# A change to a kernel

A Trainium2 kernel in Tile for eight cores. Each change is traced through the code before it is run; then its result is given, and at the end why.

## The inputs

From the reference program:

~~~python
kernel_name = 'mk_seq_preln_d1_jaxref_r8_15c86d'
~~~

The reference program's inputs, by name, type and shape, before any split over the cores:

~~~text
L0_attn_x: bfloat16 [32, 256, 128]
L0_attn_W_hg: bfloat16 [384, 128]
L0_attn_b_hg: bfloat16 [384]
L0_attn_W_out: bfloat16 [128, 192]
L0_attn_b_out: bfloat16 [128]
L0_attn_h0: bfloat16 [192]
L0_ffn_ln1_g: bfloat16 [128]
L0_ffn_ln1_b: bfloat16 [128]
L0_ffn_ln2_g: bfloat16 [128]
L0_ffn_ln2_b: bfloat16 [128]
L0_ffn_Wq: bfloat16 [128, 128]
L0_ffn_Wk: bfloat16 [128, 128]
L0_ffn_Wv: bfloat16 [128, 128]
L0_ffn_Wo: bfloat16 [128, 128]
L0_ffn_Wg: bfloat16 [128, 8]
L0_ffn_W1: bfloat16 [8, 128, 512]
L0_ffn_b1: bfloat16 [8, 512]
L0_ffn_W2: bfloat16 [8, 512, 128]
L0_ffn_b2: bfloat16 [8, 128]
~~~

## The kernel

This version passes the check below. Lines that stand in the diff are not repeated here, as marked.

~~~python
# ... lines 1 to 3 stand in the diff
F16 = mybir.dt.float16
BF = mybir.dt.bfloat16
U16 = mybir.dt.uint16
ACT = mybir.ActivationFunctionType
# ... lines 8 to 319 stand in the diff
~~~

## The check

Each version is built for the chip and then run in the instruction-level simulator with its race detector on. The run must end, and the outputs must be finite and agree with the reference within bounds. A version can fail by a data race, a semaphore race, a deadlock, NaN or inf, wrong values, a read of memory that it has not written, or a refusal by the build. The simulator fills memory that was never written with NaN and refuses most reads of bytes that still belong to an earlier tile. Tile gives a tile its slot at its first write; tiles of one tag take their slots in the order in which the code first writes them, while other ready work may be reordered; a deadlock over slots is found when the kernel is built.

## Change 1, to the kernel above

~~~diff
--- before.py
+++ after.py
@@ -1,3 +1,4 @@
+import heapq
 import math
 from concourse import mybir
 F32 = mybir.dt.float32
@@ -8,312 +9,394 @@
 ALU = mybir.AluOpType
 AX = mybir.AxisListType
 EPS = 1e-5
+NS = 4
+SC = 1.0 / math.sqrt(8.0)
 def input_shard_spec():
     return {"L0_attn_x": (("core_a", "core_b", "hbm"), None, None)}
+def weave(streams):
+    heap = [(t0, i, g) for i, (t0, g) in enumerate(streams)]
+    heapq.heapify(heap)
+    while heap:
+        t, i, g = heapq.heappop(heap)
+        try:
+            dt = next(g)
+        except StopIteration:
+            continue
+        heapq.heappush(heap, (t + dt, i, g))
 def kernel(tc, ins, outs):
     nc = tc.nc
     ins = {k: v[:] for k, v in ins.items()}
     x = ins["L0_attn_x"]
     out = outs[0][:]
-    NS = 4
+    V, S, G, T = nc.vector, nc.scalar, nc.gpsimd, nc.tensor
     with (
         tc.sbuf_pool(name="cst", bufs=1) as cst,
         tc.sbuf_pool(name="wk", bufs=2) as wk,
-        tc.sbuf_pool(name="pp", bufs=3) as pp,
+        tc.sbuf_pool(name="pp", bufs=4) as pp,
         tc.psum_pool(name="big", bufs=2) as big,
-        tc.psum_pool(name="sm", bufs=4) as sm,
+        tc.psum_pool(name="pa", bufs=2) as pa,
+        tc.psum_pool(name="pcp", bufs=1) as pcp,
+        tc.psum_pool(name="pst", bufs=1) as pst,
     ):
-        xs = []
-        for s in range(NS):
-            t = cst.tile([128, 2, 128], BF, name=f"x{s}")
-            nc.sync.dma_start(out=t[:], in_=x[s].rearrange("(p j) d -> p j d", j=2))
-            xs.append(t)
+        xs = [cst.tile([128, 2, 128], BF, name=f"x{s}") for s in range(NS)]
         whg = cst.tile([96, 4, 128], BF, name="whg")
-        nc.scalar.dma_start(out=whg[:], in_=ins["L0_attn_W_hg"].rearrange("(c p) d -> p c d", p=96))
         bhg = cst.tile([96, 4], BF, name="bhg")
         h0 = cst.tile([96, 2], BF, name="h0")
         wout = cst.tile([128, 192], BF, name="wout")
+        vecs = cst.tile([128, 4], BF, name="vecs")
+        wq4 = cst.tile([128, 4, 128], BF, name="wq4")
+        wg = cst.tile([128, 8], BF, name="wg")
+        w1 = cst.tile([128, 8, 512], BF, name="w1")
+        b1 = cst.tile([1, 4096], BF, name="b1")
+        b2 = cst.tile([8, 128], BF, name="b2")
+        w2 = cst.tile([128, 8, 4, 128], BF, name="w2")
+        woT = cst.tile([97, 2, 128], BF, name="woT")
+        nc.sync.dma_start(out=xs[0][:], in_=x[0].rearrange("(p j) d -> p j d", j=2))
+        nc.scalar.dma_start(out=whg[:], in_=ins["L0_attn_W_hg"].rearrange("(c p) d -> p c d", p=96))
         nc.scalar.dma_start(out=wout[:], in_=ins["L0_attn_W_out"])
+        S.preload_act_table(ACT.Exp)
         with nc.allow_non_contiguous_dma("tiny vectors"):
-            nc.scalar.dma_start(out=bhg[:], in_=ins["L0_attn_b_hg"].rearrange("(c p) -> p c", p=96))
-            nc.scalar.dma_start(out=h0[:], in_=ins["L0_attn_h0"].rearrange("(c p) -> p c", p=96))
-            vecs = cst.tile([128, 4], BF, name="vecs")
+            nc.sync.dma_start(out=bhg[:], in_=ins["L0_attn_b_hg"].rearrange("(c p) -> p c", p=96))
+            nc.sync.dma_start(out=h0[:], in_=ins["L0_attn_h0"].rearrange("(c p) -> p c", p=96))
+            nc.sync.dma_start(out=woT[96:97, 1, :], in_=ins["L0_attn_b_out"].unsqueeze(0))
+            for s in range(1, NS):
+                nc.sync.dma_start(out=xs[s][:], in_=x[s].rearrange("(p j) d -> p j d", j=2))
             for i, n in enumerate(["L0_ffn_ln1_g", "L0_ffn_ln1_b", "L0_ffn_ln2_g", "L0_ffn_ln2_b"]):
-                nc.gpsimd.dma_start(out=vecs[:, i : i + 1], in_=ins[n].unsqueeze(1))
-        wq4 = cst.tile([128, 4, 128], BF, name="wq4")
+                nc.sync.dma_start(out=vecs[:, i : i + 1], in_=ins[n].unsqueeze(1))
         for i, n in enumerate("qkvo"):
             nc.sync.dma_start(out=wq4[:, i, :], in_=ins["L0_ffn_W" + n])
-        wg = cst.tile([128, 8], BF, name="wg")
+        nc.sync.dma_start(out=w1[:], in_=ins["L0_ffn_W1"].rearrange("e d f -> d e f"))
+        nc.sync.dma_start(out=b1[:], in_=ins["L0_ffn_b1"].rearrange("e f -> (e f)").unsqueeze(0))
         nc.sync.dma_start(out=wg[:], in_=ins["L0_ffn_Wg"])
-        w1 = cst.tile([128, 8, 512], BF, name="w1")
-        nc.sync.dma_start(out=w1[:], in_=ins["L0_ffn_W1"].rearrange("e d f -> d e f"))
-        b1 = cst.tile([1, 4096], BF, name="b1")
-        nc.sync.dma_start(out=b1[:], in_=ins["L0_ffn_b1"].rearrange("e f -> (e f)").unsqueeze(0))
-        b2 = cst.tile([8, 128], BF, name="b2")
         nc.sync.dma_start(out=b2[:], in_=ins["L0_ffn_b2"])
-        w2 = cst.tile([128, 8, 4, 128], BF, name="w2")
         nc.sync.dma_start(out=w2[:], in_=ins["L0_ffn_W2"].rearrange("e (p c) d -> p e c d", c=4))
+        nhalf = cst.tile([128, 2], F32, name="nhalf")
+        G.memset(nhalf[:], -0.5)
+        mq = cst.tile([96, 1], F32, name="mq")
+        G.memset(mq[:], -0.25)
         idf = cst.tile([128, 128], F32, name="idf")
-        nc.gpsimd.memset(idf[:], 0.0)
-        nc.gpsimd.affine_select(out=idf[:], in_=idf[:], compare_op=ALU.not_equal, fill=1.0, base=0,
-                                pattern=[[-1, 128]], channel_multiplier=1)
+        G.memset(idf[:], 0.0)
+        G.affine_select(out=idf[:], in_=idf[:], compare_op=ALU.not_equal, fill=1.0, base=0,
+                        pattern=[[-1, 128]], channel_multiplier=1)
         ident = cst.tile([128, 128], F16, name="ident")
-        nc.gpsimd.tensor_copy(ident[:], idf[:])
+        G.tensor_copy(ident[:], idf[:])
         identb = cst.tile([128, 128], BF, name="identb")
-        nc.gpsimd.tensor_copy(identb[:], idf[:])
-        nhalf = cst.tile([128, 4], F32, name="nhalf")
-        nc.gpsimd.memset(nhalf[:], -0.5)
+        G.tensor_copy(identb[:], idf[:])
+        n1 = [cst.tile([128, 2, 128], F16, name=f"n1_{i}") for i in range(NS)]
+        n2 = [cst.tile([128, 2, 128], F32, name=f"n2_{i}") for i in range(NS)]
+        vaug = [cst.tile([128, 2, 16, 9], F16, name=f"vaug{i}") for i in range(NS)]
+        hs = [cst.tile([97, 2, 256], F16, name=f"hs{i}") for i in range(NS)]
+        qk = [cst.tile([128, 2, 256], F16, name=f"qk{i}") for i in range(NS)]
+        qm = [cst.tile([128, 4, 256], F16, name=f"qm{i}") for i in range(NS)]
+        x1s = [cst.tile([128, 2, 128], F32, name=f"x1_{i}") for i in range(NS)]
+        x2s = [cst.tile([128, 2, 128], F32, name=f"x2_{i}") for i in range(NS)]
+        mTs = [cst.tile([128, 2, 128], F16, name=f"mT{i}") for i in range(NS)]
+        wts = [cst.tile([128, 2, 8], F32, name=f"wts{i}") for i in range(NS)]
+        acs = [cst.tile([128, 2, 128], F32, name=f"ac{i}") for i in range(NS)]
+        vecf = cst.tile([128, 4], F32, name="vecf")
         hm = cst.tile([128, 4], F32, name="hm")
-        nc.vector.reduce_sum(hm[:], idf[:].rearrange("p (r j d) -> p j r d", r=4, j=4), axis=AX.XY)
-        iota8 = cst.tile([128, 8], F32, name="iota8")
-        nc.gpsimd.iota(iota8[:], pattern=[[1, 8]], base=0, channel_multiplier=0, allow_small_or_imprecise_dtypes=True)
+        iota8 = cst.tile([128, 2, 8], F32, name="iota8")
         e127 = cst.tile([1, 128], F16, name="e127")
-        nc.gpsimd.memset(e127[:], 0.0)
-        nc.gpsimd.memset(e127[:, 127:128], 1.0)
-        vecf = cst.tile([128, 4], F32, name="vecf")
-        nc.vector.tensor_copy(vecf[:], vecs[:])
-        n1 = [cst.tile([128, 2, 128], F16, name=f"n1_{i}") for i in range(NS)]
-        n2 = [cst.tile([128, 2, 128], F16, name=f"n2_{i}") for i in range(NS)]
-        for t in n1 + n2:
-            nc.gpsimd.memset(t[:, :, 127:128], 1.0)
-        vaug = [cst.tile([128, 2, 16, 9], F16, name=f"vaug{i}") for i in range(NS)]
-        for t in vaug:
-            nc.gpsimd.memset(t[:, :, :, 8:9], 1.0)
-        hs = [cst.tile([97, 2, 256], F16, name=f"hs{i}") for i in range(NS)]
-        for t in hs:
-            nc.gpsimd.memset(t[96:97, :, :], 1.0)
+        A = cst.tile([128, 128], F16, name="A")
+        A32 = cst.tile([128, 128], F32, name="A32")
+        wg32 = cst.tile([128, 8], F32, name="wg32")
+        w1f = cst.tile([128, 8, 4, 128], F16, name="w1f")
+        wgf = cst.tile([128, 8], F32, name="wgf")
         whc = cst.tile([96, 4, 128], F16, name="whc")
-        for c in range(4):
-            nc.vector.tensor_scalar(whc[:, c, 0:127], whg[:, c, 0:127], whg[:, c, 127:128], 2.0 if c < 2 else 1.0,
-                                    ALU.subtract, ALU.mult)
-        nc.vector.tensor_scalar(whc[:, 0:2, 127], bhg[:, 0:2], 2.0, None, ALU.mult)
-        nc.vector.tensor_copy(whc[:, 2:4, 127], bhg[:, 2:4])
         whT = cst.tile([128, 4, 96], F16, name="whT")
-        pt = sm.tile([128, 4, 96], F16, name="pt", tag="sm")
-        for c in range(4):
-            nc.tensor.transpose(pt[:, c, :], whc[:, c, :], ident[0:96, 0:96])
-        nc.scalar.copy(whT[:], pt[:])
-        woT = cst.tile([97, 2, 128], BF, name="woT")
-        pt2 = sm.tile([96, 2, 128], BF, name="pt2", tag="sm")
-        for c in range(2):
-            nc.tensor.transpose(pt2[:, c, :], wout[:, 96 * c : 96 * c + 96], identb[:])
-        nc.vector.tensor_scalar(woT[0:96], pt2[:], 0.25, None, ALU.mult)
-        nc.gpsimd.memset(woT[96:97, 0, :], 0.0)
-        nc.gpsimd.dma_start(out=woT[96:97, 1, :], in_=ins["L0_attn_b_out"].unsqueeze(0))
-        th0 = cst.tile([96, 2], F32, name="th0")
-        nc.scalar.activation(th0[:], h0[:], ACT.Tanh, scale=0.5)
         h0s = cst.tile([96, 2], F32, name="h0s")
-        nc.vector.scalar_tensor_tensor(h0s[:], h0[:], 2.0, th0[:], ALU.mult, ALU.max)
-        nc.vector.tensor_scalar(h0s[:], h0s[:], 1.0, 2.0, ALU.add, ALU.mult)
+        yo = cst.tile([128, NS, 256], BF, name="yo")
+        every = cst.tile([128, NS, 8, 256], BF, name="every")
+        def cp(eng, o, i):
+            if eng is S:
+                S.copy(o, i)
+            else:
+                eng.tensor_copy(o, i)
+        def prep_gru():
+            G.memset(n1[0][:, :, 127:128], 1.0)
+            yield 2.5
+            for c in (2, 3, 0, 1):
+                V.tensor_scalar(whc[:, c, 0:127], whg[:, c, 0:127], whg[:, c, 127:128], 2.0 if c < 2 else 1.0,
+                                ALU.subtract, ALU.mult)
+            V.tensor_copy(whc[:, 2:4, 127], bhg[:, 2:4])
+            V.tensor_scalar(whc[:, 0:2, 127], bhg[:, 0:2], 2.0, 1.0, ALU.mult, ALU.add)
+            yield 1.0
+            pt = pa.tile([128, 4, 96], F16, name="pt", tag="pa")
+            for c in range(4):
+                T.transpose(pt[:, c, :], whc[:, c, :], ident[0:96, 0:96])
+            S.copy(whT[:], pt[:])
+            yield 0.5
+            pt2 = pst.tile([96, 2, 128], BF, name="pt2", tag="pst")
+            for c in range(2):
+                T.transpose(pt2[:, c, :], wout[:, 96 * c : 96 * c + 96], identb[:])
+            S.mul(woT[0:96], pt2[:], 0.25)
+            G.memset(woT[96:97, 0, :], 0.0)
+            yield 0.5
+            th0 = cst.tile([96, 2], F32, name="th0")
+            S.activation(th0[:], h0[:], ACT.Tanh, scale=0.5)
+            V.scalar_tensor_tensor(h0s[:], h0[:], 2.0, th0[:], ALU.mult, ALU.max)
+            V.tensor_scalar(h0s[:], h0s[:], 1.0, 2.0, ALU.add, ALU.mult)
+            for t in hs:
+                G.memset(t[96:97, :, :], 1.0)
+            yield 0.5
+            V.reduce_sum(hm[:], idf[:].rearrange("p (r j d) -> p j r d", r=4, j=4), axis=AX.XY)
+            V.tensor_copy(vecf[:], vecs[:])
+            for t in n1[1:] + n2:
+                G.memset(t[:, :, 127:128], 1.0)
+            for t in vaug:
+                G.memset(t[:, :, :, 8:9], 1.0)
+        def prep_moe():
+            G.iota(iota8[:], pattern=[[0, 2], [1, 8]], base=0, channel_multiplier=0, allow_small_or_imprecise_dtypes=True)
+            G.memset(e127[:], 0.0)
+            G.memset(e127[:, 127:128], 1.0)
+            um = cst.tile([128, 128], F32, name="um")
+            G.affine_select(out=um[:], in_=idf[:], compare_op=ALU.not_equal, fill=-1.0, base=-127,
+                            pattern=[[0, 128]], channel_multiplier=1)
+            V.tensor_scalar(A32[:], um[:], vecf[:, 2:3], None, ALU.mult)
+            V.tensor_copy(A32[:, 127:128], vecf[:, 3:4])
+            G.tensor_copy(A[:], A32[:])
+            G.tensor_copy(wg32[:], wg[:])
+            yield 2.0
+            pw = pst.tile([128, 8], F32, name="pwg", tag="pst")
+            T.matmul(pw[:], lhsT=A32[:], rhs=wg32[:], start=True, stop=True)
+            V.tensor_copy(wgf[:], pw[:])
+            yield 1.0
+            for e in range(8):
+                pw = pst.tile([128, 512], F32, name="pw", tag="pst")
+                T.matmul(pw[:], lhsT=A[:], rhs=w1[:, e, :], start=True, stop=False)
+                T.matmul(pw[:], lhsT=e127[:], rhs=b1[:, 512 * e : 512 * e + 512], start=False, stop=True)
+                cp(S if e < 6 else V, w1f[:, e].rearrange("d c p -> d p c"), pw[:].rearrange("d (p c) -> d p c", c=4))
+                yield 0.7
         def stats(src, name):
             st = wk.tile([128, 2, 6], F32, name=f"st{name}")
             mv = wk.tile([128, 2, 2], F32, name=f"mv{name}")
             for j in range(2):
-                nc.vector.bn_stats(st[:, j, :], src[:, j, :])
-            for j in range(2):
-                nc.vector.bn_aggr(mv[:, j, :], st[:, j, :])
+                V.bn_stats(st[:, j, :], src[:, j, :])
+            for j in range(2):
+                V.bn_aggr(mv[:, j, :], st[:, j, :])
             return mv
-        x1s, x2s, res, qm, kT = [], [], [], [], []
-        for s in range(NS):
+        def front(s):
+            ev = S if s < 2 else V
             mv = stats(xs[s], "a")
             rs = wk.tile([128, 2], F32, name="rsa")
-            nc.gpsimd.tensor_scalar(rs[:], mv[:, :, 1], EPS, None, ALU.add)
-            nc.gpsimd.tensor_tensor(rs[:], rs[:], nhalf[:, 0:2], ALU.pow)
-            for j in range(2):
-                nc.vector.tensor_scalar(n1[s][:, j, 0:127], xs[s][:, j, 0:127], mv[:, j, 0:1], rs[:, j : j + 1],
-                                        ALU.subtract, ALU.mult)
-            pn = sm.tile([128, 2, 128], F16, name="pn", tag="sm")
-            for j in range(2):
-                nc.tensor.transpose(pn[:, j, :], n1[s][:, j, :], ident[:])
+            V.tensor_scalar(rs[:], mv[:, :, 1], EPS, None, ALU.add)
+            G.tensor_tensor(rs[:], rs[:], nhalf[:], ALU.pow)
+            yield 1.6
+            for j in range(2):
+                V.tensor_scalar(n1[s][:, j, 0:127], xs[s][:, j, 0:127], mv[:, j, 0:1], rs[:, j : j + 1],
+                                ALU.subtract, ALU.mult)
+            yield 0.5
+            pn = pa.tile([128, 2, 128], F16, name="pn", tag="pa")
+            for j in range(2):
+                T.transpose(pn[:, j, :], n1[s][:, j, :], ident[:])
             nT = wk.tile([128, 128, 2], F16, name="nT")
-            nc.vector.tensor_copy(nT[:].rearrange("d p j -> d j p"), pn[:])
-            hg = big.tile([96, 4, 256], F32, name="hg", tag="big")
-            for c in (2, 3, 0, 1):
-                nc.tensor.matmul(hg[:, c, :], lhsT=whT[:, c, :], rhs=nT[:].rearrange("d p j -> d (p j)"), start=True, stop=True)
+            cp(ev, nT[:].rearrange("d p j -> d j p"), pn[:])
+            yield 0.9
+            nTf = nT[:].rearrange("d p j -> d (p j)")
+            hgg = pa.tile([96, 2, 256], F32, name="hgg", tag="pa")
+            for c in range(2):
+                T.matmul(hgg[:, c, :], lhsT=whT[:, 2 + c, :], rhs=nTf, start=True, stop=True)
             tg = wk.tile([96, 2, 256], F16, name="tg")
-            nc.scalar.activation(tg[:], hg[:, 2:4, :], ACT.Tanh, scale=0.5)
+            S.activation(tg[:], hgg[:], ACT.Tanh, scale=0.5)
+            hgh = pa.tile([96, 2, 256], F32, name="hgh", tag="pa")
+            for c in range(2):
+                T.matmul(hgh[:, c, :], lhsT=whT[:, c, :], rhs=nTf, start=True, stop=True)
             th = wk.tile([96, 2, 256], F16, name="th")
-            nc.scalar.activation(th[:], hg[:, 0:2, :], ACT.Tanh, scale=0.25)
+            S.activation(th[:], hgh[:], ACT.Tanh, scale=0.25, bias=mq[:])
+            yield 1.2
+            z2 = wk.tile([96, 2, 256], F16, name="z2")
+            V.tensor_scalar(z2[:], tg[:], 1.0, None, ALU.add)
             ca = wk.tile([96, 2, 256], F16, name="ca")
-            nc.vector.tensor_scalar(ca[:], tg[:], -0.5, 0.5, ALU.mult, ALU.add)
-            z2 = wk.tile([96, 2, 256], F16, name="z2")
-            nc.vector.tensor_scalar(z2[:], tg[:], 1.0, None, ALU.add)
+            V.tensor_scalar(ca[:], tg[:], -0.5, 0.5, ALU.mult, ALU.add)
+            yield 0.4
             u = wk.tile([96, 2, 256], F16, name="u")
-            nc.vector.tensor_tensor(u[:], hg[:, 0:2, :], th[:], ALU.max)
+            V.scalar_tensor_tensor(u[:], th[:], 1.0, hgh[:], ALU.add, ALU.max)
+            yield 0.7
             cb = wk.tile([96, 2, 256], F16, name="cb")
-            nc.vector.scalar_tensor_tensor(cb[:], u[:], 1.0, z2[:], ALU.add, ALU.mult)
+            V.tensor_mul(cb[:], u[:], z2[:])
+            yield 0.4
             for c in range(2):
-                nc.vector.tensor_tensor_scan(hs[s][0:96, c, :], ca[:, c, :], cb[:, c, :], h0s[:, c : c + 1], ALU.mult, ALU.add)
-            py = sm.tile([128, 2, 128], F32, name="py", tag="sm")
-            for j in range(2):
-                nc.tensor.matmul(py[:, j, :], lhsT=hs[s][:, 0, j::2], rhs=woT[:, 0, :], start=True, stop=False)
-                nc.tensor.matmul(py[:, j, :], lhsT=hs[s][:, 1, j::2], rhs=woT[:, 1, :], start=False, stop=True)
-            x1 = cst.tile([128, 2, 128], F32, name=f"x1_{s}")
-            nc.vector.tensor_add(x1[:], py[:], xs[s][:])
-            x1s.append(x1)
+                V.tensor_tensor_scan(hs[s][0:96, c, :], ca[:, c, :], cb[:, c, :], h0s[:, c : c + 1], ALU.mult, ALU.add)
+                yield 0.65
+            py = pa.tile([128, 2, 128], F32, name="py", tag="pa")
+            for j in range(2):
+                T.matmul(py[:, j, :], lhsT=hs[s][:, 0, j::2], rhs=woT[:, 0, :], start=True, stop=False)
+                T.matmul(py[:, j, :], lhsT=hs[s][:, 1, j::2], rhs=woT[:, 1, :], start=False, stop=True)
+            x1 = x1s[s]
+            V.tensor_add(x1[:], py[:], xs[s][:])
+            yield 0.9
             mv = stats(x1, "b")
-            r = wk.tile([128, 4], F32, name="rb")
-            nc.gpsimd.tensor_scalar(r[:, 0:2], mv[:, :, 1], EPS, None, ALU.add)
-            nc.gpsimd.tensor_scalar(r[:, 2:4], mv[:, :, 1], 1.0 + EPS, EPS * EPS, ALU.mult, ALU.add)
-            nc.gpsimd.tensor_tensor(r[:], r[:], nhalf[:], ALU.pow)
+            r2 = wk.tile([128, 2], F32, name="r2")
+            V.tensor_scalar(r2[:], mv[:, :, 1], 1.0 + EPS, EPS * EPS, ALU.mult, ALU.add)
+            G.tensor_tensor(r2[:], r2[:], nhalf[:], ALU.pow)
+            yield 1.6
             nh = wk.tile([128, 2, 128], F16, name="nh")
             for j in range(2):
-                nc.vector.tensor_scalar(nh[:, j, :], x1[:, j, :], mv[:, j, 0:1], r[:, 2 + j : 3 + j], ALU.subtract, ALU.mult)
-            x2 = cst.tile([128, 2, 128], F32, name=f"x2_{s}")
-            for j in range(2):
-                nc.gpsimd.tensor_scalar(x2[:, j, :], x1[:, j, :], mv[:, j, 0:1], r[:, j : j + 1], ALU.subtract, ALU.mult)
-            x2s.append(x2)
-            ph = sm.tile([128, 2, 128], F16, name="ph", tag="sm")
-            for j in range(2):
-                nc.tensor.transpose(ph[:, j, :], nh[:, j, :], ident[:])
+                V.tensor_scalar(nh[:, j, :], x1[:, j, :], mv[:, j, 0:1], r2[:, j : j + 1], ALU.subtract, ALU.mult)
+            yield 0.5
+            ph = pa.tile([128, 2, 128], F16, name="ph", tag="pa")
+            for j in range(2):
+                T.transpose(ph[:, j, :], nh[:, j, :], ident[:])
             hT = wk.tile([128, 2, 128], F16, name="hT")
-            nc.vector.tensor_scalar(hT[:], ph[:], vecf[:, 0:1], vecf[:, 1:2], ALU.mult, ALU.add)
+            V.tensor_scalar(hT[:], ph[:], vecf[:, 0:1], vecf[:, 1:2], ALU.mult, ALU.add)
+            yield 0.8
             hTf = hT[:].rearrange("d j p -> d (j p)")
-            pq = sm.tile([128, 2, 256], F32, name="pq", tag="sm")
-            nc.tensor.matmul(pq[:, 0, :], lhsT=wq4[:, 0, :], rhs=hTf, start=True, stop=True)
-            nc.tensor.matmul(pq[:, 1, :], lhsT=wq4[:, 1, :], rhs=hTf, start=True, stop=True)
-            qT = wk.tile([128, 256], F16, name="qT")
-            nc.vector.tensor_copy(qT[:], pq[:, 0, :])
-            qms = cst.tile([128, 4, 256], F16, name=f"qm{s}")
+            pq = pa.tile([128, 2, 256], F32, name="pq", tag="pa")
+            T.matmul(pq[:, 0, :], lhsT=wq4[:, 0, :], rhs=hTf, start=True, stop=True)
+            T.matmul(pq[:, 1, :], lhsT=wq4[:, 1, :], rhs=hTf, start=True, stop=True)
+            cp(ev, qk[s][:], pq[:])
+            yield 1.0
             for j in range(4):
-                nc.vector.tensor_scalar(qms[:, j, :], qT[:], hm[:, j : j + 1], None, ALU.mult)
-            qm.append(qms)
-            ks = wk.tile([128, 1], F32, name="ks")
-            nc.vector.reduce_sum(ks[:], pq[:, 1, :], axis=AX.X)
-            nc.vector.tensor_scalar(ks[:], ks[:], 1.0 / 256, None, ALU.mult)
-            kTt = cst.tile([128, 256], F16, name=f"kT{s}")
-            nc.vector.tensor_scalar(kTt[:], pq[:, 1, :], ks[:], None, ALU.subtract)
-            kT.append(kTt)
-            pv = sm.tile([128, 2, 128], F32, name="pv", tag="sm")
-            for j in range(2):
-                nc.tensor.matmul(pv[:, j, :], lhsT=hT[:, j, :], rhs=wq4[:, 2, :], start=True, stop=True)
-            nc.vector.tensor_copy(vaug[s][:, :, :, 0:8], pv[:].rearrange("p j (h d) -> p j h d", d=8))
-        A = cst.tile([128, 128], F16, name="A")
-        um = cst.tile([128, 128], F32, name="um")
-        nc.gpsimd.affine_select(out=um[:], in_=idf[:], compare_op=ALU.not_equal, fill=-1.0, base=-127,
-                                pattern=[[0, 128]], channel_multiplier=1)
-        nc.vector.tensor_scalar(A[:], um[:], vecf[:, 2:3], None, ALU.mult)
-        nc.vector.tensor_copy(A[:, 127:128], vecf[:, 3:4])
-        w1f = cst.tile([128, 8, 4, 128], F16, name="w1f")
-        for e in range(8):
-            pw = sm.tile([128, 512], F32, name="pw", tag="sm")
-            nc.tensor.matmul(pw[:], lhsT=A[:], rhs=w1[:, e, :], start=True, stop=False)
-            nc.tensor.matmul(pw[:], lhsT=e127[:], rhs=b1[:, 512 * e : 512 * e + 512], start=False, stop=True)
-            nc.vector.tensor_copy(w1f[:, e].rearrange("d c p -> d p c"), pw[:].rearrange("d (p c) -> d p c", c=4))
-        wgf = cst.tile([128, 8], F16, name="wgf")
-        pw = sm.tile([128, 8], F32, name="pwg", tag="sm")
-        nc.tensor.matmul(pw[:], lhsT=A[:], rhs=wg[:], start=True, stop=True)
-        nc.vector.tensor_copy(wgf[:], pw[:])
-        SC = 1.0 / math.sqrt(8.0)
-        acc, n2T, wts = [], [], []
-        for s in range(NS):
-            pc = sm.tile([128, 2, 16, 9], F32, name="pc", tag="sm")
+                V.tensor_scalar(qm[s][:, j, :], qk[s][:, 0, :], hm[:, j : j + 1], None, ALU.mult)
+            pv = pa.tile([128, 2, 128], F32, name="pv", tag="pa")
+            for j in range(2):
+                T.matmul(pv[:, j, :], lhsT=hT[:, j, :], rhs=wq4[:, 2, :], start=True, stop=True)
+            cp(ev, vaug[s][:, :, :, 0:8], pv[:].rearrange("p j (h d) -> p j h d", d=8))
+            yield 0.9
+            r1 = wk.tile([128, 2], F32, name="r1")
+            G.tensor_scalar(r1[:], mv[:, :, 1], EPS, None, ALU.add)
+            G.tensor_tensor(r1[:], r1[:], nhalf[:], ALU.pow)
+            for j in range(2):
+                G.tensor_scalar(x2s[s][:, j, :], x1[:, j, :], mv[:, j, 0:1], r1[:, j : j + 1], ALU.subtract, ALU.mult)
+        pcs = {}
+        def attn(s):
+            pc = pcp.tile([128, 2, 16, 9], F32, name="pc", tag="pcp")
+            pcs[s] = pc
+            pend = None
+            def pvmm(heads, p):
+                for i, h in enumerate(heads):
+                    for qt in range(2):
+                        for kt in range(2):
+                            T.matmul(pc[:, qt, h, :], lhsT=p[:, i, kt, 128 * qt : 128 * qt + 128],
+                                     rhs=vaug[s][:, kt, h, :], start=(kt == 0), stop=(kt == 1))
             for hp in range(8):
                 sc = big.tile([128, 2, 2, 256], F32, name="sc", tag="big")
-                heads = [(hp % 4) + 4 * (2 * (hp // 4)), (hp % 4) + 4 * (2 * (hp // 4) + 1)]
+                heads = [(hp % 4) + 8 * (hp // 4), (hp % 4) + 8 * (hp // 4) + 4]
                 for i, h in enumerate(heads):
                     r, j = h // 4, h % 4
                     for kt in range(2):
-                        nc.tensor.matmul(sc[:, i, kt, :], lhsT=kT[s][32 * r : 32 * r + 32, 128 * kt : 128 * kt + 128],
-                                         rhs=qm[s][32 * r : 32 * r + 32, j, :], start=True, stop=True)
+                        T.matmul(sc[:, i, kt, :], lhsT=qk[s][32 * r : 32 * r + 32, 1, 128 * kt : 128 * kt + 128],
+                                 rhs=qm[s][32 * r : 32 * r + 32, j, :], start=True, stop=True)
                 p = pp.tile([128, 2, 2, 256], BF, name="p")
-                nc.scalar.activation(p[:], sc[:], ACT.Exp, scale=SC)
-                for i, h in enumerate(heads):
-                    for qt in range(2):
-                        for kt in range(2):
-                            nc.tensor.matmul(pc[:, qt, h, :], lhsT=p[:, i, kt, 128 * qt : 128 * qt + 128],
-                                             rhs=vaug[s][:, kt, h, :], start=(kt == 0), stop=(kt == 1))
+                S.activation(p[:], sc[:], ACT.Exp, scale=SC)
+                if pend is not None:
+                    pvmm(*pend)
+                pend = (heads, p)
+                yield 0.92
+            pvmm(*pend)
+        def post(s):
+            pc = pcs[s]
             rec = wk.tile([128, 2, 16], F32, name="rec")
-            nc.vector.reciprocal(rec[:], pc[:, :, :, 8])
+            V.reciprocal(rec[:], pc[:, :, :, 8])
             cx = wk.tile([128, 2, 16, 8], F16, name="cx")
-            nc.vector.tensor_tensor(cx[:], pc[:, :, :, 0:8], rec[:].unsqueeze(3).to_broadcast([128, 2, 16, 8]), ALU.mult)
-            pcT = sm.tile([128, 2, 128], F16, name="pcT", tag="sm")
-            for j in range(2):
-                nc.tensor.transpose(pcT[:, j, :], cx[:, j].rearrange("p h d -> p (h d)"), ident[:])
+            V.tensor_tensor(cx[:], pc[:, :, :, 0:8], rec[:].unsqueeze(3).to_broadcast([128, 2, 16, 8]), ALU.mult)
+            yield 1.0
+            pcT = pst.tile([128, 2, 128], F16, name="pcT", tag="pst")
+            for j in range(2):
+                T.transpose(pcT[:, j, :], cx[:, j].rearrange("p h d -> p (h d)"), ident[:])
             cT = wk.tile([128, 2, 128], F16, name="cT")
-            nc.vector.tensor_copy(cT[:], pcT[:])
-            po = sm.tile([128, 2, 128], F32, name="po", tag="sm")
-            for j in range(2):
-                nc.tensor.matmul(po[:, j, :], lhsT=cT[:, j, :], rhs=wq4[:, 3, :], start=True, stop=True)
+            V.tensor_copy(cT[:], pcT[:])
+            yield 0.7
+            po = pst.tile([128, 2, 128], F32, name="po", tag="pst")
+            for j in range(2):
+                T.matmul(po[:, j, :], lhsT=cT[:, j, :], rhs=wq4[:, 3, :], start=True, stop=True)
             x3 = wk.tile([128, 2, 128], F32, name="x3")
-            nc.vector.tensor_add(x3[:], po[:], x2s[s][:])
+            V.tensor_add(x3[:], po[:], x2s[s][:])
+            yield 0.8
             mv = stats(x3, "c")
             rs = wk.tile([128, 2], F32, name="rsc")
-            nc.gpsimd.tensor_scalar(rs[:], mv[:, :, 1], EPS, None, ALU.add)
-            nc.gpsimd.tensor_tensor(rs[:], rs[:], nhalf[:, 0:2], ALU.pow)
-            for j in range(2):
-                nc.vector.tensor_scalar(n2[s][:, j, 0:127], x3[:, j, 0:127], mv[:, j, 0:1], rs[:, j : j + 1],
-                                        ALU.subtract, ALU.mult)
-            pm = sm.tile([128, 2, 128], F16, name="pm", tag="sm")
-            for j in range(2):
-                nc.tensor.transpose(pm[:, j, :], n2[s][:, j, :], ident[:])
-            mT = cst.tile([128, 2, 128], F16, name=f"mT{s}")
-            nc.vector.tensor_copy(mT[:], pm[:])
-            n2T.append(mT)
-            pl = sm.tile([128, 2, 8], F32, name="pl", tag="sm")
-            for j in range(2):
-                nc.tensor.matmul(pl[:, j, :], lhsT=mT[:, j, :], rhs=wgf[:], start=True, stop=True)
+            V.tensor_scalar(rs[:], mv[:, :, 1], EPS, None, ALU.add)
+            G.tensor_tensor(rs[:], rs[:], nhalf[:], ALU.pow)
+            yield 1.6
+            for j in range(2):
+                V.tensor_scalar(n2[s][:, j, 0:127], x3[:, j, 0:127], mv[:, j, 0:1], rs[:, j : j + 1],
+                                ALU.subtract, ALU.mult)
+            G.tensor_tensor(acs[s][:], x3[:], x1s[s][:], ALU.add)
+            yield 0.5
+            pm = pst.tile([128, 2, 128], F32, name="pm", tag="pst")
+            for j in range(2):
+                T.transpose(pm[:, j, :], n2[s][:, j, :], idf[:])
+            n2T = wk.tile([128, 2, 128], F32, name="n2T")
+            V.tensor_copy(n2T[:], pm[:])
+            G.tensor_copy(mTs[s][:], n2T[:])
+            yield 1.0
+            pl = pst.tile([128, 2, 8], F32, name="pl", tag="pst")
+            for j in range(2):
+                T.matmul(pl[:, j, :], lhsT=n2T[:, j, :], rhs=wgf[:], start=True, stop=True)
             lg = wk.tile([128, 2, 8], F32, name="lg")
-            nc.vector.tensor_copy(lg[:], pl[:])
+            V.tensor_copy(lg[:], pl[:])
+            yield 0.6
             mx = wk.tile([128, 2, 8], F32, name="mx")
             ix = wk.tile([128, 2, 8], U16, name="ix")
             for j in range(2):
-                nc.vector.max(mx[:, j, :], lg[:, j, :])
-                nc.vector.max_index(ix[:, j, :], mx[:, j, :], lg[:, j, :])
+                V.max(mx[:, j, :], lg[:, j, :])
+            for j in range(2):
+                V.max_index(ix[:, j, :], mx[:, j, :], lg[:, j, :])
+            dl = wk.tile([128, 2], F32, name="dl")
+            V.tensor_sub(dl[:], mx[:, :, 0], mx[:, :, 1])
+            tw = wk.tile([128, 2], F32, name="tw")
+            S.activation(tw[:], dl[:], ACT.Tanh, scale=0.5)
             ixf = wk.tile([128, 2, 2], F32, name="ixf")
-            nc.vector.tensor_copy(ixf[:], ix[:, :, 0:2])
-            dl = wk.tile([128, 2], F32, name="dl")
-            nc.vector.tensor_sub(dl[:], mx[:, :, 0], mx[:, :, 1])
-            tw = wk.tile([128, 2], F32, name="tw")
-            nc.scalar.activation(tw[:], dl[:], ACT.Tanh, scale=0.5)
+            V.tensor_copy(ixf[:], ix[:, :, 0:2])
+            m1 = wk.tile([128, 2, 8], F32, name="m1")
+            m2 = wk.tile([128, 2, 8], F32, name="m2")
+            V.tensor_tensor(m1[:], iota8[:], ixf[:, :, 0:1].to_broadcast([128, 2, 8]), ALU.is_equal)
+            V.tensor_tensor(m2[:], iota8[:], ixf[:, :, 1:2].to_broadcast([128, 2, 8]), ALU.is_equal)
+            yield 0.8
             w12 = wk.tile([128, 2, 2], F32, name="w12")
-            nc.vector.tensor_scalar(w12[:, :, 0], tw[:], 0.5, 0.5, ALU.mult, ALU.add)
-            nc.vector.tensor_scalar(w12[:, :, 1], tw[:], -0.5, 0.5, ALU.mult, ALU.add)
-            w = cst.tile([128, 2, 8], F32, name=f"wts{s}")
-            wb = wk.tile([128, 8], F32, name="wb")
-            for j in range(2):
-                nc.vector.tensor_scalar(wb[:], iota8[:], ixf[:, j, 0:1], w12[:, j, 0:1], ALU.is_equal, ALU.mult)
-                nc.vector.tensor_scalar(w[:, j, :], iota8[:], ixf[:, j, 1:2], w12[:, j, 1:2], ALU.is_equal, ALU.mult)
-                nc.vector.tensor_add(w[:, j, :], w[:, j, :], wb[:])
-            wts.append(w)
+            V.tensor_scalar(w12[:, :, 0], tw[:], 0.5, 0.5, ALU.mult, ALU.add)
+            V.tensor_scalar(w12[:, :, 1], tw[:], -0.5, 0.5, ALU.mult, ALU.add)
+            V.tensor_mul(m1[:], m1[:], w12[:, :, 0:1].to_broadcast([128, 2, 8]))
+            V.tensor_mul(m2[:], m2[:], w12[:, :, 1:2].to_broadcast([128, 2, 8]))
+            V.tensor_add(wts[s][:], m1[:], m2[:])
             wh = wk.tile([128, 2, 8], F16, name="wh")
-            nc.vector.tensor_copy(wh[:], w[:])
-            pwt = sm.tile([8, 2, 128], F16, name="pwt", tag="sm")
-            for j in range(2):
-                nc.tensor.transpose(pwt[:, j, :], wh[:, j, :], ident[:])
+            V.tensor_copy(wh[:], wts[s][:])
+            yield 0.8
+            pwt = pst.tile([8, 2, 128], F16, name="pwt", tag="pst")
+            for j in range(2):
+                T.transpose(pwt[:, j, :], wh[:, j, :], ident[:])
             wT = wk.tile([8, 2, 128], F16, name="wT")
-            nc.vector.tensor_copy(wT[:], pwt[:])
-            pb = sm.tile([128, 2, 128], F32, name="pb", tag="sm")
-            for j in range(2):
-                nc.tensor.matmul(pb[:, j, :], lhsT=wT[:, j, :], rhs=b2[:], start=True, stop=True)
-            ac = cst.tile([128, 2, 128], F32, name=f"ac{s}")
-            nc.gpsimd.tensor_tensor(ac[:], x3[:], x1s[s][:], ALU.add)
-            nc.vector.tensor_add(ac[:], pb[:], ac[:])
-            acc.append(ac)
-        yo = cst.tile([128, NS, 256], BF, name="yo")
-        every = cst.tile([128, NS, 8, 256], BF, name="every")
-        for s in range(NS):
-            ac = acc[s]
+            V.tensor_copy(wT[:], pwt[:])
+            yield 0.6
+            pb = pst.tile([128, 2, 128], F32, name="pb", tag="pst")
+            for j in range(2):
+                T.matmul(pb[:, j, :], lhsT=wT[:, j, :], rhs=b2[:], start=True, stop=True)
+            V.tensor_add(acs[s][:], pb[:], acs[s][:])
+        def moe(s):
+            ac = acs[s]
+            pend = None
+            def second(e, h1):
+                y2 = pa.tile([128, 2, 128], F32, name="y2", tag="pa")
+                for j in range(2):
+                    for c in range(4):
+                        T.matmul(y2[:, j, :], lhsT=h1[:, c, 128 * j : 128 * j + 128], rhs=w2[:, e, c, :],
+                                 start=(c == 0), stop=(c == 3))
+                for j in range(2):
+                    dst = yo[:, s, 128 * j : 128 * j + 128] if e == 7 else ac[:, j, :]
+                    V.scalar_tensor_tensor(dst, y2[:, j, :], wts[s][:, j, e : e + 1], ac[:, j, :], ALU.mult, ALU.add)
             for e in range(8):
                 ph1 = big.tile([128, 4, 256], F32, name="ph1", tag="big")
                 for c in range(4):
-                    nc.tensor.matmul(ph1[:, c, :], lhsT=w1f[:, e, c, :], rhs=n2T[s][:].rearrange("d j p -> d (j p)"),
-                                     start=True, stop=True)
+                    T.matmul(ph1[:, c, :], lhsT=w1f[:, e, c, :], rhs=mTs[s][:].rearrange("d j p -> d (j p)"),
+                             start=True, stop=True)
                 h1 = pp.tile([128, 4, 256], F16, name="h1")
-                nc.scalar.activation(h1[:], ph1[:], ACT.Gelu_apprx_tanh)
-                y2 = sm.tile([128, 2, 128], F32, name="y2", tag="sm")
-                for j in range(2):
-                    for c in range(4):
-                        nc.tensor.matmul(y2[:, j, :], lhsT=h1[:, c, 128 * j : 128 * j + 128], rhs=w2[:, e, c, :],
-                                         start=(c == 0), stop=(c == 3))
-                for j in range(2):
-                    dst = yo[:, s, 128 * j : 128 * j + 128] if e == 7 else ac[:, j, :]
-                    nc.vector.scalar_tensor_tensor(dst, y2[:, j, :], wts[s][:, j, e : e + 1], ac[:, j, :], ALU.mult, ALU.add)
+                S.activation(h1[:], ph1[:], ACT.Gelu_apprx_tanh)
+                if pend is not None:
+                    second(*pend)
+                pend = (e, h1)
+                yield 1.05
+            second(*pend)
             with tc.collective(replica_groups=[list(range(8))], shared_outs=[every[:, s]], sems=1) as cc:
                 (recv,) = cc.sems
                 inc = cc.remote_dma_broadcast_einops(every[:, s], yo[:, s, :], remote_sem=recv, repeat="R p f -> S p R f")
                 cc.wait_inc(recv, inc, acquire=[every[:, s]])
-            nc.sync.dma_start(
-                out=out.rearrange("(r s) (p j) d -> s p r (j d)", s=NS, j=2)[s],
-                in_=every[:, s],
-            )
+            nc.sync.dma_start(out=out.rearrange("(r s) (p j) d -> s p r (j d)", s=NS, j=2)[s], in_=every[:, s])
+            yield 0.0
+        E0 = 16.0
+        streams = [(0.0, prep_gru()), (0.0, front(0)), (2.0, front(1)), (E0 - 5, front(2)), (E0 + 2, front(3)),
+                   (9.5, prep_moe())]
+        for s in range(NS):
+            streams.append((E0 + 7.4 * s, attn(s)))
+            streams.append((E0 + 7.4 * (s + 1) + 0.1, post(s)))
+            streams.append((E0 + 7.4 * 4 + 0.2 + 8.4 * s, moe(s)))
+        weave(streams)
~~~

### Trace

1. Hunks in diff order.
 - Imports and `weave`: a heap of generators ordered by `(t, i)`; it decides the order in which the code issues.
 - Pools: `pp` goes from 3 to 4; `sm` becomes `pa` (2), `pcp` (1), `pst` (1); `big` stays 2.
 - Constants and DMA: tiles are declared first, queues change, and the bias row goes to `woT[96:97, 1, :]` by the sync queue.
 - Constants on gpsimd: `nhalf`, `mq`, `idf`, `ident`, `identb`.
 - `prep_gru` fills `whc`, `whT`, `woT`, `h0s`, `hm`, `vecf`, and column 127 of `n1`, `n2`.
 - `prep_moe` fills `A`, `w1f`, `wgf`, `iota8`.
 - `front`, `attn`, `post`, `moe` are split by yields; `hg` becomes `hgg` and `hgh`; k is no longer centred.
 - `streams` sets the start times.

2. PSUM space. `big`: 4 x 256 x 4 = 4096 bytes, two banks, two slots, so 4 banks. `pa`: its widest tile, `[96, 2, 256]` F32, is 2048 bytes, 1 bank, two slots, so 2. `pcp`: 288 x 4 = 1152 bytes, 1 bank. `pst`: 512 x 4 = 2048 bytes, 1 bank. The total is 8, and the Trainium skill's PSUM page gives 8 banks per partition. It fits exactly.

3. Slots of `pcp`. `attn(0)` starts at 16.0, yields eight times 0.92, and issues its last `pvmm` at 23.36. `attn(1)` starts at 23.4, but its first write to `pc` is in the second trip, at 24.32. `post(0)` starts at 23.5 and its first segment holds both reads of the old `pc`. Those reads precede the new first write, so the release does not hang on a later write.

4. Slots of `pa`. Is there a cycle when two `hgh` tiles are live? `hgh` is last read by `V.scalar_tensor_tensor(u[:], th[:], 1.0, hgh[:], ...)`, which needs `th` and `hgh` only. It needs no later `pa` tile, so a waiting `pa` write can be served once it has run. No cycle appears.

5. Algebra of the GRU rows. The h bias column is now `2*bhg + 1`, so `hgh` is the old value plus 1. `scale=0.25, bias=mq` with -0.25 gives 0.25(h+1) - 0.25 = 0.25h, as before. `u = max(th + 1, hgh)` equals the old `max(hg, th) + 1`, and `cb = u * z2` matches. Dropping k's mean shifts all scores of one query equally, which the division by the ninth column cancels. `mq` is written before any stream starts.

6. The weave order now decides who writes before whom, so run the heap. Initial entries that matter: (0.0, 0, `prep_gru`), (0.0, 1, `front(0)`), (2.0, 2, `front(1)`).
 - t=0.0, `prep_gru`: `G.memset(n1[0][:, :, 127:128], 1.0)`, `yield 2.5`, back at 2.5.
 - t=0.0, `front(0)`: stats and `rs`, `yield 1.6`, back at 1.6.
 - t=1.6, `front(0)`: `n1[0]` columns 0 to 126, `yield 0.5`, back at 2.1.
 - t=2.0, `front(1)`: stats, back at 3.6.
 - t=2.1, `front(0)`: `pn` transposes and `nT`, `yield 0.9`, back at 3.0.
 - t=2.5, `prep_gru`: the `whc` writes, `yield 1.0`, back at 3.5.
 - t=3.0, `front(0)`: `T.matmul(hgg[:, c, :], lhsT=whT[:, 2 + c, :], rhs=nTf, ...)`.

7. Who has written `whT` at that point? Its only writer is `S.copy(whT[:], pt[:])` in `prep_gru`, in the segment that begins at 3.5. The generator is on the heap at 3.5 while `front(0)` is popped at 3.0. Thus the code issues four matmuls reading `whT` (two for `hgg`, two for `hgh`) before any instruction that writes it.

8. Could reordering by the scheduler close this? The tracked dependences follow the order of the code: the matmul would have no write of `whT` in front of it, and the later `S.copy` would become a write after a read. Nothing makes the matmul wait for the copy; the later copy must instead come after the reads. `cst` has one allocation of the name `whT`, and no DMA or memset touches it earlier. The read therefore finds a tile with no written bytes.

9. Is the same true of `n1[1]`? `front(1)`, started at 2.0, is back at 3.6 for columns 0:127 and at 4.1 for `T.transpose(pn[:, j, :], n1[s][:, j, :], ident[:])`, over all 128 columns. Column 127 of `n1[1]` is set by `for t in n1[1:] + n2`, in `prep_gru`'s last segment. That generator runs at 0, 2.5, 3.5, 4.0, 4.5 and 5.0, so the memset is at 5.0, after the transpose at 4.1. A second read of unwritten bytes follows.

10. The remaining moved writes. `h0s` is written at 4.5; `front(0)` scans at 3.0 + 1.2 + 0.4 + 0.7 + 0.4 = 5.7. The ones row of `hs` is set at 4.5, `py` reads it at 7.0. `vecf` and `hm` come at 5.0; `front(0)` first needs them at 10.0 and 11.8. `vaug` column 8 is set at 5.0, read from 16.92 on. `prep_moe` starts at 9.5 and ends near 18.1; `moe(0)` starts at 45.8. `n2` for `front` streams plays no part; `post(0)` reads it near 28. These orders close.

11. Router path: `n2` is F32 and is transposed with `idf`, also F32, into an F32 `pm`; `wgf` and `n2T` are both F32. Gpsimd additions such as `G.tensor_copy(mTs[s][:], n2T[:])` read SBUF, not PSUM, as the Trainium skill's GPSIMD page demands. No refusal is visible there.

12. Weighing. The `whT` read at 3.0 against its write at 3.5 is fixed by Python at build time and is met on every schedule; `n1[1]` column 127 is a second read issued before its write. A NaN further on would only be the consequence of the unwritten read. The forecast is a failure by reading memory that was never written, with a small chance that it is reported as a refusal or a NaN.

Verdict before the run: it reads memory that it has not written, or goes out of bounds (chance of passing: 4 in 100).

### Result

The version read memory that it had not written, or went out of bounds.

~~~text
concourse.bass_interp.WorkerFailure: Worker process crashed during simulation: 1 (exit code 1), 2 (exit code 1), 3 (exit code 1), 4 (exit code 1), 5 (exit code 1), 6 (exit code 1), 7 (exit code 1), 8 (exit code 1)
Worker 1 raised RuntimeError: Attempt to read data for sbuf tensor whT_221 (id: 81) accessed memory that's uninitialized
(The other workers' errors are in this exception's `raised`, and on stderr.)
~~~

## Trying a fix

Steps 6 and 7 found it: worker 1 stops on whT_221, the tile whT, read by front(0)'s matmuls at 3.0 before prep_gru's copy at 3.5. Step 9's n1[1] column, read at 4.1 but set at 5.0, is the same slip and is mended too.

~~~diff
--- before.py
+++ after.py
@@ -114,6 +114,7 @@
                 eng.tensor_copy(o, i)
         def prep_gru():
-            G.memset(n1[0][:, :, 127:128], 1.0)
-            yield 2.5
+            for t in n1:
+                G.memset(t[:, :, 127:128], 1.0)
+            yield 1.5
             for c in (2, 3, 0, 1):
                 V.tensor_scalar(whc[:, c, 0:127], whg[:, c, 0:127], whg[:, c, 127:128], 2.0 if c < 2 else 1.0,
@@ -142,5 +143,5 @@
             V.reduce_sum(hm[:], idf[:].rearrange("p (r j d) -> p j r d", r=4, j=4), axis=AX.XY)
             V.tensor_copy(vecf[:], vecs[:])
-            for t in n1[1:] + n2:
+            for t in n2:
                 G.memset(t[:, :, 127:128], 1.0)
             for t in vaug:
~~~

prep_gru now resumes at 1.5, 2.5, 3.0, 3.5 and 4.0, so whT is written at 2.5, before its read at 3.0, and every n1 column 127 at 0.0. The pool totals stay the same. Between hgh and its last read at most one later pa tile is first written, so two slots suffice. The hidden risk is numerical: uncentred keys and the folded GRU bias have not yet been compared with the reference. Chance of passing: 86 in 100.

The patched version passed the check.

The run confirms that nothing reads unwritten bytes and that the values agree, uncentred keys and folded bias included; the patched version was not run on a chip. The patch cures both faults and keeps the interleaving; it issues the `n1` memsets first and every later `prep_gru` segment 1.0 earlier. With `yield 1.5` alone the `n1[1]` memset would come at 4.0, just before 4.1, so the hoist adds margin; neither hunk was tested alone.

## Why change 1 failed

The rule that decides it comes from the code and the message. Tile takes dependences from the order in which the code issues the accesses, so a read issued before the only write has no producer to wait for. Before the change, straight-line code wrote these tiles ahead of the loop that reads them.

On a chip (not run) nothing would make the matmuls wait for the copy, so they would use leftover SBUF contents and give wrong values.

The trace in hindsight. The forecast of a failure was right. Steps 6 and 7 decided it, and the times and the bank total they and steps 2, 9 and 10 give hold when recounted. Step 9's second fault is not in the printed message, because the run stopped at the first; in the patched version that memset is issued at 0.0. The result settles the doubt in step 12 about a refusal or NaN: the simulator stopped at the read itself. The slot arguments in steps 3 and 4 fit the passing run, as the build found no deadlock in the patched version.

To carry over. When straight-line setup is turned into generators merged by start times and yields, add up the yields and check that each tile's writing segment is popped before the first segment that reads it.
